# A change to a kernel

A Trainium2 kernel in raw Bass. Each change is traced through the code before it is run; then its result is given, and at the end why.

## The inputs

From the reference program:

~~~python
kernel_name = 'mk_decoder_postln_d1_seqx_r8_4365b9'
~~~

The reference program's inputs, by name, type and shape:

~~~text
x: float32 [8, 128, 128]
ctx_1024: float32 [8, 77, 128]
L0_attn_w_qkv: float32 [128, 3072]
L0_attn_w_conv: float32 [16, 1, 13, 1]
L0_attn_w_fc: float32 [1024, 128]
L0_attn_b_fc: float32 [128]
L0_ffn_gate_w: float32 [128, 8]
L0_ffn_w1: float32 [8, 128, 512]
L0_ffn_b1: float32 [8, 512]
L0_ffn_w2: float32 [8, 512, 128]
L0_ffn_b2: float32 [8, 128]
~~~

## The kernel

This version passes the check below. Parts that the changes do not touch are left out, as marked.

~~~python
from contextlib import ExitStack
import concourse.bass as bass
from concourse import mybir
F32 = mybir.dt.float32
U32 = mybir.dt.uint32
ALU = mybir.AluOpType
ACT = mybir.ActivationFunctionType
AX_X = mybir.AxisListType.X
P = 128
B, N, D = 8, 128, 128
H, DH = 16, 64
M = 32
L = N // M
ITERS = 6
K = 13
S = 77
E, F = 8, 512
FK = F // P
PAIRS = H // 2
HG = H // 4
# ... lines 21 to 23 left out
NB = B * N // P + E - 1
EPS = 1e-5
# ... lines 26 to 32 left out
ROW = D + 2
NS = 4
LOADS = ((NS, 6), (6, NB))
# ... lines 36 to 42 stand in the diff
def cubic_factors():
    r = 4.0
    for _ in range(60):
# ... lines 46 to 48 left out
def program(nc, x, ctx_in, w_qkv, w_conv, w_fc, b_fc, gate_w, w1, b1, w2, b2, out):
    ctx = ExitStack()
    with ctx:
        def sb(name, shape, dtype=F32):
            return ctx.enter_context(nc.sbuf_tensor(name, shape, dtype))
        def sem(name):
            return ctx.enter_context(nc.semaphore(name))
        banks = ctx.enter_context(nc.psum_tensor("banks", [P, 8, BANK], F32))
        bank = [banks[:, i, :] for i in range(8)]
# ... lines 58 to 60 left out
        x_sb = sb("x_sb", [P, B, D])
# ... lines 62 to 80 left out
        ctxe = sb("ctxe", [S, B, DE])
        res = sb("res", [P, 2 * DE])
        ctxT = sb("ctxT", [P, B, S])
        xb = sb("xb", [P, B, D])
        gw = sb("gw", [P, E])
        b1T = sb("b1T", [P, E * FK])
        st = sb("st", [P, 1440])
        prio = sb("prio", [P, E])
# ... lines 89 to 95 stand in the diff
        expert_u = sb("expert_u", [1, NB], U32)
        number_u = sb("number_u", [P, NB], U32)
        xl = E3T[:, 1, 0:B * M]
        b1n = YT[0:E * FK, 0, 0:P]
        bfc = YT[:, 1, 0:D]
# ... lines 101 to 108 left out
        gx = v_flat[0:S, 0:1024].rearrange("p (b n) -> p b n", b=B)
        w2s = E3[:].rearrange("p b g n -> p (b g n)").rearrange("p (e k d) -> p e k d", e=E, k=FK)
        y = wqkv[:, 0:1024].rearrange("p (b d) -> p b d", b=B)
# ... lines 112 to 118 stand in the diff
        chosen = [A1[:].rearrange("p b h m -> p (b h m)")[:, BANK * n:BANK * n + NS * P] for n in range(2, 8)]
        chosen += [YT[:, n, 0:NS * P] for n in range(2)]
        qk_flat = qkl[:].rearrange("p a w c -> p (a w c)")
        xs = WT[:].rearrange("p w a d -> p (w a d)")[:, 0:NB * ROW].rearrange("p (j c) -> p j c", j=NB)
        xsT = qk_flat[:, 0:NB * P].rearrange("p (j t) -> p j t", j=NB)
        ys = qk_flat[:, NB * P:2 * NB * P].rearrange("p (j d) -> p j d", j=NB)
        w1b = gg_flat[:, 0:W1_SLOTS * F].rearrange("p (s f) -> p s f", s=W1_SLOTS)
        hT = gg_flat[:, 2048:2048 + 3 * F].rearrange("p (s c) -> p s c", s=3)
        yt = gg_flat[:, 4096:4096 + 4 * D].rearrange("p (s d) -> p s d", s=4)
        b2b = gg_flat[:, 5120:5120 + B2_SLOTS * D].rearrange("p (s d) -> p s d", s=B2_SLOTS)
# ... lines 129 to 135 left out
        ve, ac = sem("vector_step"), sem("scalar_step")
# ... lines 137 to 158 left out
        attn_mm, var_ready, std_ready, x1_ready = sem("attn_mm"), sem("var_ready"), sem("std_ready"), sem("x1_ready")
        x1T_mm, x1T_ready, cs_mm, gx_ready, xa_mm = (sem("x1T_mm"), sem("x1T_ready"), sem("cs_mm"), sem("gx_ready"),
                                                     sem("xa_mm"))
        x2_ready, res_ready, gsum_ready, gwc_ready = sem("x2_ready"), sem("res_ready"), sem("gsum_ready"), sem("gwc_ready")
        ctxg_mm, ctxe_ready, nmr_ready = sem("ctxg_mm"), sem("ctxe_ready"), sem("nmr_ready")
        gate_scaled, gate_exp, weight_ready = sem("gate_scaled"), sem("gate_exp"), sem("weight_ready")
        counting_ready, slot_no_ready, chosen_ready, sorted_mm = (sem("counting_ready"), sem("slot_no_ready"),
# ... lines 166 to 173 stand in the diff
        xsT_mm, xsT_ready = sem("xsT_mm"), sem("xsT_ready")
        up_mm, h_ready, down_mm, ys_ready = sem("up_mm"), sem("h_ready"), sem("down_mm"), sem("ys_ready")
        down_read, slot_var, slot_rstd, rows_sent = (sem("down_read"), sem("slot_var"), sem("slot_rstd"),
# ... lines 177 to 181 left out
        xs_dram = nc.dram_tensor("sorted_tokens", (NB * P, ROW), F32)
        toeplitz = bass.AP(padded, 0, [[1, P], [2 * P - 1, H], [1, N]])
        cols = {}
        at = 0
        for name, n in (("mx2", GROUPS), ("rs2", GROUPS), ("cs", GROUPS), ("rows", GROUPS), ("peak", 2), ("pk", 2),
# ... lines 187 to 194 stand in the diff
            cols[name] = (at, n)
            at += n
        assert at <= 1440
        def stat(name, lo=0, n=None):
            a, k = cols[name]
            return st[:, a + lo:a + lo + (k if n is None else n)]
        steps = ITERS * CH
        def expert_numbers(engine, lo, hi):
            _, values = nc.values_load_multi_w_load_instructions(expert_u[0:1, lo:hi], engines=[engine], min_val=0,
                                                                 max_val=E - 1)
            return list(values)
        def xa(n):
            return banks[:, XA_BANK[n]:XA_BANK[n] + 2, 0:2 * DE].rearrange("p k (b c) -> p k b c", b=2)
        def xa_of(b):
            return xa(b // HB)[:, b % HB // 2, b % 2, :]
# ... lines 210 to 219 left out
        def _(sp):
# ... lines 221 to 227 left out
            sp.dma_start(bfc, b_fc.rearrange("(a d) -> a d", a=1).broadcast_to([P, D])).then_inc(in_bfc, 16)
# ... lines 229 to 259 left out
            for n, (lo, hi) in enumerate(LOADS):
                sp.dma_start(xs[:, lo:hi, :], slot_rows(xs_dram)[:, lo:hi, :]).then_inc(xs_loaded[n], 16)
            for j in range(EARLY, EARLY + 2):
                second_bias(j)
            for j in range(EARLY + 2, NB):
# ... lines 265 to 267 left out
            sp.wait_ge(rows_sent, 16 * NB)
        @block.gpsimd
        def _(pool):
            nc.gpsimd.memset(stat("mhalf"), -0.5).then_inc(minus_half, 1)
            nc.gpsimd.memset(stat("carry", HB * E, E), 0.0).then_inc(pads_zero, 1)
# ... lines 273 to 280 left out
            nc.gpsimd.memset(ones[:], 1.0).then_inc(const_ready, 1)
            for e in range(E):
                nc.gpsimd.memset(prio[:, e:e + 1], float(E - e)).then_inc(const_ready, 1)
# ... lines 284 to 294 stand in the diff
                nc.gpsimd.memset(below[:, e, 0:e], 1.0).then_inc(route_const, 1)
            pool.wait_ge(taps_zero, 1)
            pool.wait_ge(in_taps, 16)
# ... lines 298 to 300 left out
            nc.gpsimd.tensor_scalar(tapr[:, P - 1:P], tapr[:, P - 1:P], 1.0, None, ALU.add).then_inc(taps_ready, 1)
            pool.wait_ge(ident_ready, 1)
            for q in range(4):
                eye = ident[quad(q), quad(q)]
                nc.gpsimd.tensor_scalar(eye_a[quad(q), :], eye, QA, None, ALU.mult).then_inc(const_ready, 1)
# ... lines 306 to 311 stand in the diff
            nc.gpsimd.tensor_tensor(xb[:], x_sb[:], bfc.unsqueeze(1).broadcast_to([P, B, D]), ALU.add
                                    ).then_inc(xb_ready, 1)
            pool.wait_ge(c_ready, 1)
            for n in range(2):
                nc.gpsimd.tensor_scalar(V[:, 16 * n:16 * n + 16, 1, :], A2[:, 16 * n:16 * n + 16], stat("c"), None,
                                        ALU.mult).then_inc(W0_ready, 1)
            for b in range(B):
                pool.wait_ge(rsum3, b + 1)
                nc.gpsimd.tensor_tensor(E3[:, b], E3[:, b], stat("r3", HG * b, HG).unsqueeze(2)
                                        .broadcast_to([P, HG, N]), ALU.mult).then_inc(attn3_ready, 1)
                pool.wait_ge(rsum1, b + 1)
                nc.gpsimd.tensor_tensor(A1[:, b], A1[:, b], stat("rs1", H * b, H).unsqueeze(2)
                                        .broadcast_to([P, H, M]), ALU.mult).then_inc(A1_ready, 1)
# ... lines 325 to 327 left out
            for n in range(NS):
                nc.gpsimd.tensor_scalar(slot_no[:, P * n:P * n + P], counting[:], float(P * n), None, ALU.add
# ... lines 330 to 335 left out
            def deviation(n):
                lo = HB * (n % 2)
                pool.wait_ge(var_ready, n + 1)
                nc.gpsimd.tensor_tensor(stat("rstd", lo, HB), stat("sd", lo, HB), stat("mhalf").broadcast_to([P, HB]),
                                        ALU.pow).then_inc(std_ready, 1)
            def sort_rows(n, lo, hi):
                pool.wait_ge(x2_ready, hi)
# ... lines 343 to 358 left out
                nc.gpsimd.tensor_tensor(stat("rstd", j, 1), stat("sd", j, 1), stat("mhalf"), ALU.pow
                                        ).then_inc(slot_rstd, 1)
            slot_deviation(0)
            for j in range(NB):
                if j + 1 < NB:
                    slot_deviation(j + 1)
                pool.wait_ge(number_ready, B + 1 + sum(j >= lo for lo, _ in LOADS))
# ... lines 366 to 371 left out
        def _(pe):
            mm, tr = nc.tensor.matmul, nc.tensor.transpose
# ... lines 374 to 441 left out
            def scale():
                pe.wait_ge(const_ready, 1)
                pe.wait_ge(cinv_ready, 1)
                mm(bank[3][:, 256:257], ones[:], stat("cinv")[0:1, :], start=True, stop=True).then_inc(c_mm, 1)
            def head_values(n, first, second):
                for p in range(4 * n, 4 * n + 4):
                    for w in range(2):
                        k = slice(DH * w, DH * w + DH)
                        c = P * (p % 4)
                        i = mm(bank[second if w else first][:, c:c + P], WT[k, 2, p, :], wfc[k, p, :],
                               start=True, stop=True)
                i.then_inc(NV_mm, 1)
            def first_contexts():
                for b in range(4):
                    i = tr(bank[0][:, S * b:S * b + S], ctxn[:, b, :], ident[0:S, 0:S])
                i.then_inc(ctxT_mm, 1)
            def small_transposes():
# ... lines 459 to 465 stand in the diff
            def squares(n):
                for g in range(16 * n, 16 * n + 16):
                    for q in range(4):
                        t = A2T[quad(q), g, :]
                        i = mm(bank[3 + n][quad(q), M * (g % 16):M * (g % 16) + M], t, t, start=True, stop=True)
                i.then_inc(P0_mm, 1)
# ... lines 472 to 481 left out
            for s in range(B + 5):
# ... lines 483 to 519 left out
                if 4 <= s < B + 4:
# ... lines 521 to 524 left out
                    mm(bank[0][:], x_sb[:, b, :], E3T[:, b % 2, :], start=True, stop=True).then_inc(YT_mm, 1)
# ... lines 526 to 624 left out
            halves = (range(0, B // 2), range(B // 2, B))
# ... lines 626 to 630 left out
            for b in halves[0]:
                attention_output(b)
            for b in halves[1]:
# ... lines 634 to 636 left out
            def transposed(src, ready, n, done):
                for b in halves[n]:
# ... lines 639 to 641 left out
            def context_scores(n):
                pe.wait_ge(x1T_ready, n + 1)
                for b in halves[n]:
                    i = mm(bank[2 + n][0:S, N * (b % 4):N * (b % 4) + N], ctxT[:, b, :], xTn[:, N * b:N * b + N],
                           start=True, stop=True)
                i.then_inc(cs_mm, 1)
# ... lines 648 to 659 stand in the diff
            def context_values(n):
                pe.wait_ge(gx_ready, n + 1)
                pe.wait_ge(ctxe_ready, 1)
                for b in halves[n]:
                    i = mm(xa_of(b), gx[:, b, :], ctxe[:, b, :], start=False, stop=(b % 2 == 1))
                i.then_inc(xa_mm, 1)
            width = (1 + HB) * E
            def earlier_half():
                for b in range(HB):
                    mm(bank[1][:, 0:width], ones_pp[:],
                       stat("gm0", (HB + b) * E, E).unsqueeze(1).broadcast_to([P, 1 + HB, E]), start=(b == 0), stop=False)
                pe.wait_ge(carry_ready, 1)
                mm(bank[1][:, 0:width], ones[:], stat("carry")[0:1, :], start=False, stop=False)
            def ranks(n):
                pe.wait_ge(sel_ready, n + 1)
                mm(bank[n][:, 0:width], before[:], stat(f"gm{n}", HB * E, width), start=(n == 0), stop=False)
                for k in range(1, 1 + HB):
                    i = mm(bank[n][:, 0:width], ones_pp[:], stat(f"gm{n}", (HB - k) * E, width),
                           start=False, stop=(k == HB))
                i.then_inc(rank_mm, 1)
            def sorted_cleared():
                pe.wait_ge(xs_zero, 1)
                pe.wait_ge(number_ready, B)
                for n in range(2):
                    mm(bank[2 + n][:, 0:2 * ROW], ones[:], xs[0:1, 0:2, :], start=True, stop=False)
            def sorted_rows(n):
                pe.wait_ge(weight_ready, n + 1)
                for b in halves[n]:
                    pe.wait_ge(x2_ready, b + 1)
                    pe.wait_ge(chosen_ready, b + 1)
                    for j in range(NS):
                        i = mm(bank[2 + j // 2][:, ROW * (j % 2):ROW * (j % 2) + ROW], chosen[b][:, P * j:P * j + P],
# ... lines 692 to 694 left out
            def keep_busy(n):
                for _ in range(n):
                    mm(bank[2][:, 0:P], ones_pp[:], ident[:], start=True, stop=True)
# ... lines 698 to 701 left out
            context_gates()
            residual(0)
# ... lines 704 to 711 stand in the diff
            ranks(1)
            keep_busy(3)
            sorted_cleared()
            sorted_rows(0)
            sorted_rows(1)
            def tokens_transposed(j):
                if j < NS:
                    pe.wait_ge(rows_stored[j // 2], 1)
                else:
                    pe.wait_ge(xs_loaded[sum(j >= lo for lo, _ in LOADS[1:])], 16)
                    pe.wait_ge(xsT_ready, j - 1)
                tr(bank[T_BANKS[j] if j < NS else 6 + j % 2][:, 0:P], xs[:, j, 0:D], ident[:]).then_inc(xsT_mm, 1)
            def down(j):
# ... lines 725 to 727 left out
                for k in range(FK):
                    i = mm(bank[4 + j % 2][:, 0:D], hT[:, j % 3, P * k:P * k + P], w2s[:, experts[j], k, :],
# ... lines 730 to 756 left out
        def _(act):
            for i in range(2):
                act.wait_ge(xl_ready, i + 1)
                nc.scalar.copy(xT[:, BANK * i:BANK * (i + 1)], bank[i][:]).then_inc(xT_ready, 1)
# ... lines 761 to 766 left out
            for p in range(1, PAIRS, 2):
                act.wait_ge(qkl_mm, p + 1)
                nc.scalar.copy(qkl[:, p], bank[QKL_BANKS[p]][:].rearrange("p (w c) -> p w c", w=2)).then_inc(qkl_odd, 1)
# ... lines 770 to 780 left out
            def head_values(n, first, second):
                act.wait_ge(NV_mm, n + 1)
                nc.scalar.copy(NV[:, 8 * n:8 * n + 8:2, :], bank[first][:].rearrange("p (a d) -> p a d", a=4)
                               ).then_inc(ac, 1)
                nc.scalar.copy(NV[:, 8 * n + 1:8 * n + 8:2, :], bank[second][:].rearrange("p (a d) -> p a d", a=4)
                               ).then_inc(NV_ready, 1)
            def contexts(n):
                act.wait_ge(ctxT_mm, n + 1)
                nc.scalar.copy(ctxT[:, 4 * n:4 * n + 4, :],
                               bank[7 * n][:, 0:4 * S].rearrange("p (a s) -> p a s", a=4)).then_inc(ctxT_ready, 1)
            def small_transposes():
                contexts(1)
                nc.scalar.copy(counting[:], bank[7][:, BANK - P:BANK]).then_inc(counting_ready, 1)
                nc.scalar.mul(gwc, bank[7][:, BANK - P - E:BANK - P], -1.0 / D).then_inc(gsum_ready, 1)
                nc.scalar.copy(b1T[:], bank[7][:, 4 * S:4 * S + E * FK]).then_inc(b1T_ready, 1)
# ... lines 796 to 803 left out
            for s in range(B + 5):
                if 4 <= s < B + 4:
                    act.wait_ge(YT_mm, s - 3)
                    nc.scalar.copy(YT[:, (s - 4) % 2, :], bank[0][:]).then_inc(YT_ready, 1)
                if s < B:
# ... lines 809 to 811 left out
                    for g in range(HG):
                        nc.scalar.activation(E3[:, s, g, :], bank[5 + s % 2][:, N * g:N * g + N], ACT.Exp,
                                             bias=stat("nm3", HG * s + g, 1), scale=DH ** -0.5 / L,
                                             accum_out=stat("s3", HG * s + g, 1)).then_inc(exp3_done, 1)
# ... lines 816 to 822 left out
                if s >= 5:
                    b = s - 5
                    act.wait_ge(R_mm, b + 1)
                    nc.scalar.copy(R[:, b], bank[3 + b % 2][:].rearrange("p (g d) -> p g d", g=HG)).then_inc(R_ready, 1)
            for k in range(steps):
# ... lines 828 to 836 left out
                if last:
                    nc.scalar.mul(V[:, GC * c:GC * c + GC, 1, :], ps[:, :, 1, :], 0.25).then_inc(V_ready, 1)
                else:
                    nc.scalar.mul(V[:, GC * c:GC * c + GC], ps, 0.25).then_inc(V_ready, 1)
            for b in range(1, B, 2):
                act.wait_ge(CT_mm, b + 1)
                nc.scalar.copy(CT[:, b], bank[4 + b % 4][:].rearrange("p (g n) -> p g n", g=HG)).then_inc(CT_odd, 1)
            def values(b):
                act.wait_ge(U_mm, b + 1)
                nc.scalar.copy(U[:, b], bank[b % 4][:].rearrange("p (g d) -> p g d", g=HG)).then_inc(U_scalar, 1)
            def transposed(n, done, ready):
                act.wait_ge(done, n + 1)
                nc.scalar.copy(xTn[:, BANK * n:BANK * n + BANK], bank[n][:]).then_inc(ready, 1)
            def context_gelu(n):
                act.wait_ge(cs_mm, n + 1)
                nc.scalar.activation(gx[:, 4 * n:4 * n + 4, :], bank[2 + n][0:S, :].rearrange("p (b n) -> p b n", b=4),
# ... lines 853 to 858 left out
            def second_norm(n):
                for b in range(HB * n, HB * n + HB):
                    nc.scalar.activation(x2[:, b, :], xa_of(b)[:, 0:D], ACT.Identity, bias=stat("nmr", b, 1),
                                         scale=stat("rstd", b, 1)).then_inc(x2_ready, 1)
            def gate_weights(n):
                act.wait_ge(gate_scaled, n + 1)
                gs = stat("gs", HB * E * n, HB * E)
                nc.scalar.activation(gs, gs, ACT.Exp).then_inc(gate_exp, 1)
# ... lines 867 to 883 stand in the diff
            def tokens_transposed(j):
                act.wait_ge(xsT_mm, j + 1)
                nc.scalar.copy(xsT[:, j, :], bank[T_BANKS[j] if j < NS else 6 + j % 2][:, 0:P]).then_inc(xsT_ready, 1)
            act.wait_ge(xs_cleared, 16)
            act.wait_ge(sorted_mm, 1)
            nc.scalar.copy(xs[:, 0:2, :], bank[2][:, 0:2 * ROW].rearrange("p (j c) -> p j c", j=2)).then_inc(rows_stored[0], 1)
            for j in range(NS):
                tokens_transposed(j)
            for j in range(NB):
                if NS < j + 1 < NB:
# ... lines 894 to 897 left out
                for k in range(FK):
                    nc.scalar.activation(hT[:, j % 3, P * k:P * k + P], bank[j % 3][:, P * k:P * k + P], ACT.Gelu,
                                         bias=b1T3[:, experts[j], k:k + 1]).then_inc(h_ready, 1)
# ... lines 901 to 907 left out
        def _(dve):
            v = nc.vector
            count = [0]
            def step(ins):
                ins.then_inc(ve, 1)
                count[0] += 1
            def settle():
                dve.wait_ge(ve, count[0])
# ... lines 916 to 922 left out
            for i in range(2):
# ... lines 924 to 928 left out
                v.tensor_tensor(A2[:, g], ps, stat("mx2", 16 * i, 16).unsqueeze(2).broadcast_to([P, 16, M]),
                                ALU.subtract).then_inc(sim2_shift, 1)
            for i in range(2):
# ... lines 932 to 937 left out
                v.tensor_tensor(A2[:, g], A2[:, g], stat("rs2", 16 * i, 16).unsqueeze(2).broadcast_to([P, 16, M]),
                                ALU.mult).then_inc(A2_ready, 1)
# ... lines 940 to 955 left out
            v.tensor_reduce(stat("peak", 1, 1), stat("rows"), AX_X, ALU.max).then_inc(peak_ready, 1)
# ... lines 957 to 963 left out
            for s in range(B + 3):
                if s == 1:
                    dve.wait_ge(gsum_ready, 1)
                    dve.wait_ge(in_gate, 16)
                    v.tensor_tensor(gwc, gwc, gw[:], ALU.add).then_inc(gwc_ready, 1)
                if s < B:
# ... lines 970 to 973 left out
                    step(v.tensor_reduce(stat("nm3", HG * s, HG),
                                         bank[5 + s % 2][:].rearrange("p (g n) -> p g n", g=HG), AX_X, ALU.max))
                    settle()
                    v.tensor_tensor(A1[:, s], ps, stat("mx1", H * s, H).unsqueeze(2).broadcast_to([P, H, M]),
                                    ALU.subtract).then_inc(sim1_shift, 1)
                    v.tensor_scalar(stat("nm3", HG * s, HG), stat("nm3", HG * s, HG), -DH ** -0.5 / L, None,
                                    ALU.mult).then_inc(max3_ready, 1)
# ... lines 981 to 989 left out
                if 1 <= s < B + 1:
                    b = s - 1
                    dve.wait_ge(exp3_done, HG * (b + 1))
                    v.reciprocal(stat("r3", HG * b, HG), stat("s3", HG * b, HG)).then_inc(rsum3, 1)
                    dve.wait_ge(exp1_done, b + 1)
# ... lines 995 to 1001 stand in the diff
            dve.wait_ge(const_ready, 1 + E + 4)
            for k in range(steps):
# ... lines 1004 to 1010 left out
                step(v.scalar_tensor_tensor(out=GB[:, g], in0=V[:, g, 0, :], scalar=QB,
                                            in1=eye_a[:].unsqueeze(1).broadcast_to([P, GC, M]),
                                            op0=ALU.mult, op1=ALU.add))
                dve.wait_ge(PV_mm, k + 1)
                ps = bank[c % 2][:].rearrange("p (g w m) -> p g w m", g=GC, w=2)
                if last:
                    v.scalar_tensor_tensor(out=MM[:, g, 1, :], in0=V[:, g, 1, :], scalar=ROOT, in1=ps[:, :, 1, :],
                                           op0=ALU.mult, op1=ALU.subtract).then_inc(MQ_ready, 1)
                else:
                    v.scalar_tensor_tensor(out=MM[:, g].rearrange("p g w m -> p (g w m)"),
                                           in0=V[:, g].rearrange("p g w m -> p (g w m)"), scalar=ROOT,
                                           in1=bank[c % 2][:], op0=ALU.mult, op1=ALU.subtract).then_inc(MQ_ready, 1)
                settle()
                v.tensor_tensor(Q[:, g, :], GB[:, g], ps[:, :, 0, :], ALU.add).then_inc(MQ_ready, 1)
# ... lines 1025 to 1034 left out
            def variance(n, rows):
                lo = HB * (n % 2)
                for b in range(lo, lo + HB):
                    step(v.bn_stats(stat("bn", 6 * b, 6), rows(b)))
                settle()
                for b in range(lo, lo + HB):
                    step(v.bn_aggr(stat("mv", 2 * b, 2), stat("bn", 6 * b, 6)))
                settle()
                v.tensor_scalar(stat("sd", lo, HB), mean_var(lo)[:, :, 1], EPS, None, ALU.add).then_inc(var_ready, 1)
            def mean_var(lo):
                return stat("mv", 2 * lo, 2 * HB).rearrange("p (b w) -> p b w", w=2)
            def first_norm(n):
                lo = HB * n
                dve.wait_ge(attn_mm, n + 1)
                step(v.tensor_tensor(y[:, lo:lo + HB, :], xb[:, lo:lo + HB, :],
                                     bank[4 + n][:].rearrange("p (b d) -> p b d", b=HB), ALU.add))
                settle()
                variance(n, lambda b: y[:, b, :])
                dve.wait_ge(std_ready, n + 1)
                for b in range(lo, lo + HB):
                    v.tensor_scalar(x1[:, b, :], y[:, b, :], stat("mv", 2 * b, 1), stat("rstd", b, 1),
                                    ALU.subtract, ALU.mult).then_inc(x1_ready, 1)
            he = [P, HB, E]
            def half(name, n, k=1):
                return stat(name, HB * k * n, HB * k)
# ... lines 1060 to 1066 stand in the diff
                settle()
                step(v.tensor_tensor(half("gp", n, E).rearrange("p (k b e) -> p k b e", k=2, b=2), z,
                                     half("gmx", n).rearrange("p (k b) -> p k b", k=2).unsqueeze(3).broadcast_to(pairs),
                                     ALU.subtract))
                gm = grid(stat(f"gm{n}", HB * E, HB * E))
                settle()
                step(v.scalar_tensor_tensor(out=gm, in0=grid(half("gp", n, E)), scalar=0.0,
                                            in1=prio[:].unsqueeze(1).broadcast_to(he), op0=ALU.is_ge, op1=ALU.mult))
                settle()
                step(v.tensor_reduce(half("gsm", n), gm, AX_X, ALU.max))
# ... lines 1077 to 1105 stand in the diff
                settle()
                step(v.tensor_tensor(slots, slots, grid(stat(f"gm{n}", HB * E, HB * E)), ALU.mult))
                settle()
                step(v.tensor_reduce(half("slot", n), slots, AX_X, ALU.add))
                settle()
                v.tensor_copy(slot_u[:, HB * n:HB * n + HB], half("slot", n)).then_inc(slot_ready, 1)
            def first_slots():
                dve.wait_ge(rank_mm, 1)
# ... lines 1114 to 1126 stand in the diff
                step(v.tensor_tensor(stat("base"), stat("room"), stat("start"), ALU.subtract))
            def second_slots():
# ... lines 1129 to 1137 stand in the diff
                step(v.tensor_tensor(stat("start"), stat("move"), stat("base"), ALU.add))
# ... lines 1139 to 1146 stand in the diff
                settle()
                step(v.tensor_tensor(held, stat("cum", 0, E)[0:1, :].unsqueeze(1).broadcast_to([1, EARLY, E]),
                                     block_no[:, 0:EARLY].unsqueeze(2).broadcast_to([1, EARLY, E]), ALU.is_le))
                settle()
                step(v.tensor_reduce(stat("bexp", 0, EARLY)[0:1, :], held, AX_X, ALU.add))
                settle()
                v.tensor_scalar(expert_u[:, 0:EARLY], stat("bexp", 0, EARLY)[0:1, :], float(E - 1), None, ALU.min
                                ).then_inc(expert_ready, 1)
            def other_experts():
                n = NB - EARLY
# ... lines 1157 to 1163 stand in the diff
                step(v.tensor_tensor(held, stat("cum")[0:1, :].unsqueeze(1).broadcast_to([1, n, 2 * E]),
                                     block_no[:, EARLY:].unsqueeze(2).broadcast_to([1, n, 2 * E]), ALU.is_le))
                settle()
                step(v.tensor_reduce(bexp, held, AX_X, ALU.add))
                settle()
                step(v.scalar_tensor_tensor(out=bexp, in0=held[:, :, E - 1], scalar=-float(E), in1=bexp,
# ... lines 1170 to 1197 stand in the diff
                dve.wait_ge(b2_in[j % B2_SLOTS], 16 * (j // B2_SLOTS + 1))
                if j >= 4:
                    dve.wait_ge(ys_ready, j - 3)
                v.tensor_tensor(yt[:, j % 4, :], bank[4 + j % 2][:, 0:D], b2b[:, j % B2_SLOTS, :], ALU.add
                                ).then_inc(down_read, 1)
            def numbers_taken(lo, hi):
                v.tensor_scalar(number_u[:, lo:hi], xs[:, lo:hi, D + 1], NO_ROW, None, ALU.add).then_inc(number_ready, 1)
            def normed(j):
                dve.wait_ge(slot_rstd, j + 1)
                v.tensor_scalar(ys[:, j, :], yt[:, j % 4, :], stat("mv", 2 * j, 1), stat("rstd", j, 1),
                                ALU.subtract, ALU.mult).then_inc(ys_ready, 1)
# ... lines 1209 to 1214 left out
            for j in range(NB):
                with_bias(j)
                for n, (lo, hi) in enumerate(LOADS):
# ... lines 1218 to 1231 left out
                v.tensor_scalar(stat("sd", j, 1), stat("mv", 2 * j + 1, 1), EPS, None, ALU.add).then_inc(slot_var, 1)
# ... lines 1233 to 1249 left out
~~~

## The check

Each version is built for the chip and then run in the instruction-level simulator with its race detector on. The run must end, and the outputs must be finite and agree with the reference within bounds. A version can fail by a data race, a semaphore race, a deadlock, NaN or inf, wrong values, a read of memory that it has not written, or a refusal by the build. The simulator fills memory that was never written with NaN and refuses most reads of bytes that still belong to an earlier tile.

## Change 1, to the kernel above

~~~diff
--- before.py
+++ after.py
@@ -36,7 +36,8 @@
 NO_ROW = 2048.0
 W1_SLOTS, B2_SLOTS = 4, 8
 HB = B // 2
-DE = D + E
+DE = D + E + 1
+ROUND = 1.5 * 2.0 ** 30
 EARLY = 4
 T_BANKS = (6, 7, 4, 5)
 XA_BANK = (6, 4)
@@ -89,7 +90,6 @@
         before = sb("before", [P, P])
         ones_pp = sb("ones_pp", [P, P])
         counting = sb("counting", [P, P])
-        full_at = sb("full_at", [P, 8])
         below = sb("below", [P, E, E])
         block_no = sb("block_no", [1, NB])
         slot_u = sb("slot_u", [P, B], U32)
@@ -112,7 +112,8 @@
         x1 = wqkv[:, 1024:2048].rearrange("p (b d) -> p b d", b=B)
         xTn = wqkv[:, 2048:3072]
         ctxn = ctxe[:, :, 0:D]
-        gwc = res[:, D:DE]
+        gwc = res[:, D:D + E]
+        gwm = res[:, D:DE]
         x2e = MM[:].rearrange("p g w m -> p (g w m)")[:, 0:B * ROW].rearrange("p (b c) -> p b c", b=B)
         x2 = x2e[:, :, 0:D]
         slot_no = E3T[:].rearrange("p s c -> p (s c)")[:, 0:NS * P]
@@ -166,8 +167,8 @@
                                                                   sem("chosen_ready"), sem("sorted_mm"))
         in_gate, pos_ready, number_ready = sem("in_gate"), sem("pos_ready"), sem("number_ready")
         minus_half, pads_zero = sem("minus_half"), sem("pads_zero")
-        route_const, sel_ready, rank_mm = (sem("route_const"), sem("sel_ready"),
-                                                       sem("rank_mm"))
+        route_const, sel_ready, rank_mm, squares_ready = (sem("route_const"), sem("sel_ready"),
+                                                       sem("rank_mm"), sem("squares_ready"))
         slot_ready, expert_ready, carry_ready = sem("slot_ready"), sem("expert_ready"), sem("carry_ready")
         xs_zero, xs_cleared, xs_sent = sem("xs_zero"), sem("xs_cleared"), sem("xs_sent")
         xs_loaded = [sem(f"xs_loaded{n}") for n in range(len(LOADS))]
@@ -187,8 +188,8 @@
                         ("prod", 1), ("cinv", 1), ("c", 1), ("mx1", B * H), ("rs1", B * H), ("nm3", B * HG),
                         ("s3", B * HG), ("r3", B * HG), ("bn", 6 * NB), ("mv", 2 * NB), ("sd", NB), ("rstd", NB),
                         ("mhalf", 1), ("pos", 1),
-                        ("gmx", B), ("grs", B), ("gp", B * E), ("gs", B * E), ("nmr", B), ("gsm", B),
-                        ("gm0", (1 + 2 * HB) * E), ("gm1", (1 + 2 * HB) * E), ("cmp", E * 8), ("tri", E * E),
+                        ("gmx", B), ("nm", HB), ("grs", B), ("gp", B * E), ("gs", B * E), ("nmr", B), ("gsm", B),
+                        ("gm0", (1 + 2 * HB) * E), ("gm1", (1 + 2 * HB) * E), ("tri", E * E),
                         ("nb0", E), ("nb", E), ("start", E), ("base", E), ("cum", 2 * E), ("room", E), ("move", E),
                         ("carry", (1 + HB) * E), ("over", HB * E),
                         ("slots", HB * E), ("slot", B), ("bexp", NB)):
@@ -284,11 +285,9 @@
             nc.gpsimd.memset(before[:], 1.0).then_inc(route_const, 1)
             nc.gpsimd.memset(ones_pp[:], 1.0).then_inc(route_const, 1)
             nc.gpsimd.memset(below[:], 0.0).then_inc(route_const, 1)
-            for k in range(8):
-                nc.gpsimd.memset(full_at[:, k:k + 1], float(P * k)).then_inc(route_const, 1)
             for j in range(NB):
-                nc.gpsimd.memset(block_no[:, j:j + 1], float(j)).then_inc(route_const, 1)
-            pool.wait_ge(route_const, 3 + 8 + NB)
+                nc.gpsimd.memset(block_no[:, j:j + 1], float(P * j)).then_inc(route_const, 1)
+            pool.wait_ge(route_const, 3 + NB)
             nc.gpsimd.affine_select(out=before[:], in_=before[:], compare_op=ALU.is_gt, fill=0.0, base=0,
                                     pattern=[[1, P]], channel_multiplier=-1).then_inc(route_const, 1)
             for e in range(1, E):
@@ -306,6 +305,7 @@
             pool.wait_ge(const_ready, 1 + E + 4)
             nc.gpsimd.tensor_copy(res[:, 0:D], ident[:]).then_inc(res_ready, 1)
             nc.gpsimd.memset(res[:, DE:2 * DE], 0.0).then_inc(res_ready, 1)
+            nc.gpsimd.memset(res[:, DE - 1:DE], 1.0 / D).then_inc(res_ready, 1)
             pool.wait_ge(xT_ready, 2)
             nc.gpsimd.tensor_copy(xTr, xT[:].rearrange("p (b n) -> p b n", b=B)[:, :, ::-1]).then_inc(xTr_ready, 1)
             pool.wait_ge(in_bfc, 16)
@@ -459,7 +459,7 @@
                 for b in range(4, B):
                     tr(bank[7][:, S * (b % 4):S * (b % 4) + S], ctxn[:, b, :], ident[0:S, 0:S])
                 tr(bank[7][:, 4 * S:4 * S + E * FK], b1n, ident[0:E * FK, 0:E * FK])
-                pe.wait_ge(route_const, 3 + 8 + NB + E)
+                pe.wait_ge(route_const, 3 + NB + E)
                 pe.wait_ge(in_gate, 16)
                 mm(bank[7][:, BANK - P - E:BANK - P], ones_pp[:], gw[:], start=True, stop=True)
                 mm(bank[7][:, BANK - P:BANK], ones_pp[:], before[:], start=True, stop=True).then_inc(ctxT_mm, 1)
@@ -648,12 +648,12 @@
             def context_gates():
                 pe.wait_ge(ctxT_ready, 2)
                 pe.wait_ge(gwc_ready, 1)
+                pe.wait_ge(res_ready, 3)
                 for b in range(B):
-                    i = mm(bank[0][0:S, E * b:E * b + E], ctxT[:, b, :], gwc, start=True, stop=True)
+                    i = mm(bank[0][0:S, (E + 1) * b:(E + 1) * (b + 1)], ctxT[:, b, :], gwm, start=True, stop=True)
                 i.then_inc(ctxg_mm, 1)
-            def residual(n):
-                pe.wait_ge(res_ready, 2)
-                for b in halves[n]:
+            def residual(n, lo=0, hi=HB):
+                for b in halves[n][lo:hi]:
                     at, w = DE * (b % 2), DE * (2 - b % 2)
                     mm(bank[XA_BANK[n] + b % HB // 2][:, at:at + w], xTn[:, N * b:N * b + N], res[:, 0:w],
                        start=(b % 2 == 0), stop=False)
@@ -704,8 +704,9 @@
             transposed(x1, x1_ready, 1, x1T_mm)
             context_values(0)
             context_scores(1)
-            residual(1)
+            residual(1, 0, 2)
             ranks(0)
+            residual(1, 2, HB)
             context_values(1)
             earlier_half()
             keep_busy(5)
@@ -867,17 +868,26 @@
             transposed(0, x1T_mm, x1T_ready)
             context_gelu(0)
             act.wait_ge(ctxg_mm, 1)
-            nc.scalar.copy(ctxe[:, :, D:DE], bank[0][0:S, 0:B * E].rearrange("p (b e) -> p b e", b=B)
+            nc.scalar.copy(ctxe[:, :, D:DE], bank[0][0:S, 0:B * (E + 1)].rearrange("p (b e) -> p b e", b=B)
                            ).then_inc(ctxe_ready, 1)
             transposed(1, x1T_mm, x1T_ready)
             context_gelu(1)
             nc.scalar.preload_act_table(ACT.Exp)
+            def squares():
+                act.wait_ge(xa_mm, 2)
+                nc.scalar.mul(stat("nm").rearrange("p (k b) -> p k b", k=2), xa(1)[:, :, :, DE - 1], -1.0).then_inc(ac, 1)
+                act.wait_ge(ac, 3)
+                for b in range(HB, B):
+                    i = nc.scalar.activation(x2[:, b, :], xa_of(b)[:, 0:D], ACT.Square, bias=stat("nm", b - HB, 1),
+                                             accum_out=stat("sd", b, 1))
+                    i.then_inc(squares_ready, 1)
             for n in range(2):
                 act.wait_ge(nmr_ready, n + 1)
                 act.wait_ge(std_ready, 3 + n)
                 gate_weights(n)
                 second_norm(n)
                 if n == 0:
+                    squares()
                     act.wait_ge(expert_ready, 1)
                     experts = expert_numbers(mybir.EngineType.Activation, 0, EARLY)
             nc.scalar.preload_act_table(ACT.Gelu)
@@ -995,7 +1005,7 @@
                     step(v.tensor_reduce(stat("rs1", H * b, H), A1[:, b], AX_X, ALU.add))
                     settle()
                     v.reciprocal(stat("rs1", H * b, H), stat("rs1", H * b, H)).then_inc(rsum1, 1)
-            dve.wait_ge(route_const, 3 + 8 + NB + 1)
+            dve.wait_ge(route_const, 3 + NB + 1)
             step(v.tensor_reduce(stat("pos"), before[:], AX_X, ALU.add))
             settle()
             v.tensor_scalar(stat("pos"), stat("pos"), -1.0, float(N - 1), ALU.mult, ALU.add).then_inc(pos_ready, 1)
@@ -1060,7 +1070,7 @@
             def grid(a):
                 return a.rearrange("p (b e) -> p b e", e=E)
             def select(n):
-                z = xa(n)[:, :, :, D:DE]
+                z = xa(n)[:, :, :, D:D + E]
                 pairs = [P, 2, 2, E]
                 dve.wait_ge(xa_mm, n + 1)
                 step(v.tensor_reduce(half("gmx", n).rearrange("p (k b) -> p k b", k=2), z, AX_X, ALU.max))
@@ -1077,29 +1087,32 @@
                 settle()
                 v.tensor_tensor(gm, gm, half("gsm", n).unsqueeze(2).broadcast_to(he), ALU.is_equal
                                 ).then_inc(sel_ready, 1)
-            def second_variance(n):
-                variance(2 + n, lambda b: xa_of(b)[:, 0:D])
+            def second_variance():
+                variance(2, lambda b: xa_of(b)[:, 0:D])
+            def squares_scaled():
+                dve.wait_ge(squares_ready, HB)
+                v.tensor_scalar(half("sd", 1), half("sd", 1), 1.0 / D, EPS, ALU.mult, ALU.add).then_inc(var_ready, 1)
             def shift_and_scale(n):
                 dve.wait_ge(std_ready, 3 + n)
                 v.tensor_tensor(grid(half("gs", n, E)), grid(half("gp", n, E)),
                                 half("rstd", n).unsqueeze(2).broadcast_to(he), ALU.mult).then_inc(gate_scaled, 1)
-                v.scalar_tensor_tensor(out=half("nmr", n), in0=mean_var(HB * n)[:, :, 0], scalar=-1.0,
-                                       in1=half("rstd", n), op0=ALU.mult, op1=ALU.mult).then_inc(nmr_ready, 1)
+                if n == 0:
+                    v.scalar_tensor_tensor(out=half("nmr", 0), in0=mean_var(0)[:, :, 0], scalar=-1.0,
+                                           in1=half("rstd", 0), op0=ALU.mult, op1=ALU.mult).then_inc(nmr_ready, 1)
+                else:
+                    v.tensor_tensor(half("nmr", 1), stat("nm"), half("rstd", 1), ALU.mult).then_inc(nmr_ready, 1)
             def token_weights(n):
                 dve.wait_ge(gate_exp, n + 1)
                 step(v.tensor_reduce(half("grs", n), grid(half("gs", n, E)), AX_X, ALU.add))
                 settle()
                 v.reciprocal(x2e[:, HB * n:HB * n + HB, D], half("grs", n)).then_inc(weight_ready, 1)
             ee = [P, E, E]
-            cmp3 = grid(stat("cmp"))
             tri = grid(stat("tri"))
             def blocks_needed(n, out):
-                step(v.tensor_tensor(cmp3, bank[n][:, HB * E:HB * E + E].unsqueeze(2).broadcast_to(ee),
-                                     full_at[:].unsqueeze(1).broadcast_to(ee), ALU.is_gt))
-                settle()
-                step(v.tensor_reduce(stat(out), cmp3, AX_X, ALU.add))
-                settle()
-                step(v.tensor_tensor(tri, below[:], stat(out).unsqueeze(1).broadcast_to(ee), ALU.mult))
+                step(v.tensor_scalar(stat(out), bank[n][:, HB * E:HB * E + E], (P - 1) / 2, ROUND, ALU.add, ALU.add))
+                settle()
+                step(v.scalar_tensor_tensor(out=tri, in0=stat(out).unsqueeze(1).broadcast_to(ee), scalar=-ROUND,
+                                            in1=below[:], op0=ALU.add, op1=ALU.mult))
                 settle()
             def slots_of(n):
                 slots = grid(stat("slots"))
@@ -1114,13 +1127,14 @@
                 blocks_needed(0, "nb0")
                 step(v.tensor_reduce(stat("start"), tri, AX_X, ALU.add))
                 settle()
-                step(v.scalar_tensor_tensor(out=grid(stat("slots")), in0=stat("start").unsqueeze(1).broadcast_to(he),
-                                            scalar=float(P), in1=grid(bank[0][:, 0:HB * E]),
-                                            op0=ALU.mult, op1=ALU.add))
-                v.tensor_scalar(grid(stat("carry", 0, HB * E))[0:1], stat("start")[0:1, :].unsqueeze(1).broadcast_to([1, HB, E]),
-                                float(P), None, ALU.mult).then_inc(carry_ready, 1)
+                step(v.tensor_tensor(grid(stat("slots")), stat("start").unsqueeze(1).broadcast_to(he),
+                                     grid(bank[0][:, 0:HB * E]), ALU.add))
+                v.tensor_copy(grid(stat("carry", 0, HB * E))[0:1], stat("start")[0:1, :].unsqueeze(1).broadcast_to([1, HB, E])
+                              ).then_inc(carry_ready, 1)
+                shift_and_scale(0)
                 slots_of(0)
-                step(v.tensor_tensor(stat("cum", 0, E), stat("start"), stat("nb0"), ALU.add))
+                step(v.scalar_tensor_tensor(out=stat("cum", 0, E), in0=stat("nb0"), scalar=-ROUND, in1=stat("start"),
+                                            op0=ALU.add, op1=ALU.add))
                 settle()
                 step(v.tensor_scalar(stat("room"), stat("cum", 0, E), -1.0, stat("cum", E - 1, 1), ALU.mult, ALU.add))
                 settle()
@@ -1129,9 +1143,7 @@
                 dve.wait_ge(rank_mm, 2)
                 rank = grid(bank[1][:, 0:HB * E])
                 over = grid(stat("over"))
-                step(v.tensor_scalar(over, rank, 1.0 / P, None, ALU.mult))
-                settle()
-                step(v.tensor_tensor(over, over, stat("cum", 0, E).unsqueeze(1).broadcast_to(he), ALU.is_ge))
+                step(v.tensor_tensor(over, rank, stat("cum", 0, E).unsqueeze(1).broadcast_to(he), ALU.is_ge))
                 blocks_needed(1, "nb")
                 step(v.tensor_reduce(stat("move"), tri, AX_X, ALU.add))
                 settle()
@@ -1139,8 +1151,7 @@
                 settle()
                 step(v.tensor_tensor(over, over, stat("start").unsqueeze(1).broadcast_to(he), ALU.mult))
                 settle()
-                step(v.scalar_tensor_tensor(out=grid(stat("slots")), in0=over, scalar=float(P), in1=rank,
-                                            op0=ALU.mult, op1=ALU.add))
+                step(v.tensor_tensor(grid(stat("slots")), over, rank, ALU.add))
                 slots_of(1)
             def first_experts():
                 held = stat("mx1", 0, EARLY * E)[0:1, :].rearrange("p (j e) -> p j e", j=EARLY)
@@ -1157,7 +1168,8 @@
                 held = stat("mx1", 0, n * 2 * E)[0:1, :].rearrange("p (j e) -> p j e", j=n)
                 first, second = stat("cum", 0, E)[0:1, :], stat("cum", E, E)[0:1, :]
                 bexp = stat("bexp", EARLY, n)[0:1, :]
-                step(v.tensor_tensor(second, stat("move")[0:1, :], stat("nb")[0:1, :], ALU.add))
+                step(v.scalar_tensor_tensor(out=second, in0=stat("nb")[0:1, :], scalar=-ROUND, in1=stat("move")[0:1, :],
+                                            op0=ALU.add, op1=ALU.add))
                 settle()
                 step(v.tensor_tensor(second, second, stat("room")[0:1, :], ALU.add))
                 settle()
@@ -1170,28 +1182,28 @@
                                             op0=ALU.mult, op1=ALU.add))
                 settle()
                 v.tensor_scalar(expert_u[:, EARLY:], bexp, float(E - 1), None, ALU.min).then_inc(expert_ready, 1)
-            def choose(n):
-                for b in range(HB * n, HB * n + HB):
+            def choose(lo, hi):
+                for b in range(lo, hi):
                     v.tensor_scalar(chosen[b], slot_no, stat("slot", b, 1), None, ALU.is_equal).then_inc(chosen_ready, 1)
             dve.wait_ge(xb_ready, 1)
             first_norm(0)
             first_norm(1)
             dve.wait_ge(pads_zero, 5)
-            dve.wait_ge(route_const, 3 + 8 + NB + E)
+            dve.wait_ge(route_const, 3 + NB + E)
             dve.wait_ge(slot_no_ready, NS)
             select(0)
-            second_variance(0)
+            second_variance()
             first_slots()
-            shift_and_scale(0)
             select(1)
             token_weights(0)
-            second_variance(1)
             first_experts()
-            choose(0)
+            choose(0, 2)
+            squares_scaled()
+            choose(2, HB)
             shift_and_scale(1)
             second_slots()
             token_weights(1)
-            choose(1)
+            choose(HB, B)
             other_experts()
             def with_bias(j):
                 dve.wait_ge(down_mm, j + 1)
~~~

### Trace

1. Hunks in order.
- DE goes from 136 to 137; ROUND = 1.5·2^30 is new; full_at is dropped.
- gwc = res[:, 128:136], gwm = res[:, 128:137].
- Semaphore squares_ready is added; stat gains nm (4 columns) and loses cmp (64).
- block_no holds P·j; route_const counts lose 8.
- Pool memsets res column 136 to 1/D, so res_ready reaches 3.
- context_gates uses 9 columns per batch in bank 0; residual(1) is split around ranks(0).
- ACT gains squares(), reading banks 4 and 5, writing nm, x2 and sd.
- DVE: select slices D:D+E; variance for half 1 comes from ACT; block arithmetic moves to slot units; shift_and_scale(0) and choose are reordered.

2. Widths. ctxe is [77, 8, 137] and ctxn is its first 128 columns. res is 274 wide: 0:128 identity, 128:136 gate, 136 is 1/D, 137:274 zero. The three Pool writes are disjoint, and ACT/DVE write only 128:136. An even batch writes `w = 2*DE` = 274 columns with start; an odd one writes 137 at offset 137 without start. 274·4 = 1096 B fits a 2 KiB bank. Bank 0 takes 72 columns of gates. SBUF growth is 32 + 8 − 32 = 8 bytes per partition by size; the total cannot be formed from the printed lines. stat shrinks by 60 columns.

3. Who writes column 136 before its first read? `memset(res[:, DE - 1:DE], 1.0 / D).then_inc(res_ready, 1)` is third, and context_gates waits `res_ready, 3` along with gwc_ready. residual lost its own wait, but context_gates() precedes residual(0) on PE, so all three writes are covered.

4. Does the new column carry the mean? residual gives x1 @ (1/D). The gates matmul gives the ctx row mean in ctxe column 136, and context_values adds gx.T times it. The sum is the mean of the full row, as 1/128 is exact. select takes only D:D+E, so the max ignores it.

5. route_const. 3 memsets + NB, then affine_select (+1), then 7 memsets of below: 3+NB+8 = 3+NB+E. PE and DVE wait for that, and the Pool wait is 3+NB. The counts agree, and no printed use of full_at remains.

6. Rounding. The ulp between 2^30 and 2^31 is 128. A count of 0 gives 63.5, rounding to 0; 1 gives 64.5, rounding to 128; 128 gives 191.5, rounding to 128; 129 gives 192.5, rounding to 256. No integer count produces a tie, and count+63.5 is exact. So stat(out) = ROUND + 128·ceil(count/128), and `scalar=-ROUND ... op0=ALU.add, op1=ALU.mult` recovers it exactly. A settle stands between the two.

7. Units. start is now 128·blocks, carry copies it without the P factor, and the slots of half 0 are start + rank. cum = nb0 − ROUND + start. room and base are linear in it. In second_slots rank already holds carry, so `over = rank >= cum` equals the old rank/P test. move uses tri of nb, and over·start is added without P. second = nb − ROUND + move, plus room. held compares with block_no = P·j in both expert functions. Each reader of nb0 and nb subtracts ROUND, and no reader was left in block units.

8. PE order. residual(1, 0, 2) writes bank 4 for b = 4, 5; ranks(0) writes bank 0; residual(1, 2, 4) writes bank 5 for b = 6, 7. first_norm's reads of banks 4 and 5 are behind context_scores(1), which waits x1T_ready 2. Bank 0's gates were read before ctxe_ready, waited in context_values(0).

9. Could waits form a cycle? DVE in first_slots passes rank_mm 1 (PE needs sel_ready 1, from select(0)), then waits std_ready 3. Pool gives that from var_ready 3 (second_variance, issued earlier). Pool's intermediate lines are left out, but x2_ready itself depends on std_ready 3, so a sort cannot sensibly stand before it. ACT then passes gate_scaled 1 and nmr_ready 1, does second_norm(0), and waits xa_mm 2. PE reaches context_values(1) after ranks(0), needing gx_ready 2, which ACT issued earlier. DVE goes through select(1), token_weights(0), first_experts and choose(0, 2), then waits squares_ready 4. ACT needs none of those before squares. var_ready 4 leads to std_ready 4, then shift_and_scale(1). No cycle.

10. squares() ordering. ac: head_values increments once per call, and n = 0, 1 covers 16 heads, so 2 before; the mul makes 3, and `act.wait_ge(ac, 3)` orders nm before the bias pointer reads. Left-out ACT lines could increment ac as well; no printed one does. DVE reads sd and nm after squares_ready 4, and nm completion is ordered through the ac wait. half("sd", 1) is columns 4..7, the ones accum_out fills, and deviation(3) uses lo = 4. The old reads of sd[4:8] in deviation(1) lie behind std_ready 2, x1 and xa_mm.

11. Square writes junk into x2[:, 4:8]. Consumers wait x2_ready, which squares does not increment. second_norm(1) overwrites it after nmr_ready 2, which follows squares_ready 4. token_weights(0) writes column D of batches 0..3, other bytes. Bias −mean gives (x−mean)²; the sum times 1/D plus EPS is the variance. nmr = nm·rstd = −mean·rstd, the sign second_norm wants. An fp32 PSUM input to ACT is legal, and Square is a cheap function which the Trainium skill (ScalarE: Activation LUTs) does not treat as an expensive anchor.

12. Do two engines touch one bank? After xa_mm 2, ACT squares reads banks 4 and 5 while DVE select(1) reads the same banks at D:D+E. Nothing orders these: ACT may arrive during or after select(1). Both are reads, so no bytes change. The Trainium skill (PSUM page) says two engines on one bank × quadrant collide on silicon, reads against reads included. Under the check's definition of a race this is the sole exposure. Whether its detector counts two reads is not stated, and no datum is written there by either. Before the change, second_norm(0) read banks 6/7 while select(1) read 4/5, so this overlap is new.

13. Remaining: rank banks. blocks_needed reads bank n after rank_mm; keep_busy writes bank 2 after gx_ready 2. Transposes into banks 4/5 come after sorted rows, hence after select(1) and second_norm(1).

14. Weighing. Arithmetic, counts, initialisation and waits close. The riskiest new access is the ACT read of banks 4/5 next to select(1); `act.wait_ge(xa_mm, 2)` orders it after the writes, leaving only an unordered read pair. The forecast is a pass, with a bank conflict report as the main alternative.

Verdict before the run: it passes the check (chance of passing: 69 in 100).

### Result

The version failed with a data race.

~~~text
PsumBankConflict: PSUM bank conflict (core 0): DVE READ(banks) and the earlier Activation READ(banks) both use PSUM bank 4, partitions 0-31, and nothing orders them: the earlier instruction is Activation instruction #140 and engine DVE is only synchronized with Activation instructions through #134.
Prior Instruction I-3262 : ACT Activation wait:S[xa_mm]>=2 out=[dt.float32@st_set+647:[[1440, 128], [1, 4]]] in=[dt.float32@banks_set+2184:[[4096, 128], [512, 2], [137, 2]], 0, -1, 0] func=ActivationFunctionType.Identity  update:S[scalar_step]++1
Current Instruction I-4357 : DVE TensorReduce wait:S[xa_mm]>=2 out=[dt.float32@st_set+643:[[1440, 128], [1, 4]]] in=[dt.float32@banks_set+2176:[[4096, 128], [512, 2], [137, 2], [1, 8]]] op=AluOpType.max axis=AxisListType.X  update:S[vector_step]++1
~~~

## Trying a fix

Step 12 found it: the Activation read, #140, is the `nm` multiply in `squares()`; the DVE TensorReduce is the maximum in `select(1)`, both on bank 4 behind `xa_mm` 2. A repair must order all of `squares()` against `select(1)`; `sel_ready` 2 ends that selection.

~~~diff
--- before.py
+++ after.py
@@ -876,4 +876,5 @@
             def squares():
                 act.wait_ge(xa_mm, 2)
+                act.wait_ge(sel_ready, 2)
                 nc.scalar.mul(stat("nm").rearrange("p (k b) -> p k b", k=2), xa(1)[:, :, :, DE - 1], -1.0).then_inc(ac, 1)
                 act.wait_ge(ac, 3)
~~~

The increment to `sel_ready` 2 follows a settle behind both bank reads in `select(1)`, so every read in `squares()` comes later. DVE reaches that increment before `squares_scaled()` waits for `squares_ready`, and its earlier needs, `rank_mm` 1 and `std_ready` 3, do not depend on `squares()`, so no cycle appears. The remaining risk is a second fault, such as an unprinted `ac` increment that would spoil the count of 3; a pass is the likelier outcome. Chance of passing: 83 in 100.

The patched version passed the check.

The pass confirms that the check finds no unordered pair left and that the rest of the change holds with the patch; it was not run on a chip. The patch cures the fault, with more order than needed: `squares()` also waits for the three VectorE instructions of `select(1)` after the subtract, which touch no PSUM, and gives up that overlap. The wait on `xa_mm` is now implied. The forecast's unprinted `ac` increment was a guess.

## Why change 1 failed

The deciding rule is on the PSUM page of the Trainium skill: two engines on one bank × quadrant at the same time collide, read against read included. Before the change, ScalarE read `xa(1)` only in `second_norm(1)`, behind `nmr_ready` 2, which VectorE issued after its own reads. On a chip, overlapping reads would raise `PSUM_COLLISION`, status 1004, and mostly return wrong data.

The trace in hindsight. Step 12 found the exact pair, then let it go. It wrote "Both are reads, so no bytes change" and "Whether its detector counts two reads is not stated". The check names data races without saying whether two reads count, but the PSUM page counts reads against reads and measures wrong data in the readers. So harmlessness was assumed against the rule the step itself cited.

Its "ACT may arrive during or after select(1)" is also too narrow: the message names ScalarE's read as the earlier one. Step 14 then ranked the "unordered read pair" as the riskiest access and still forecast a pass.

The printed code sufficed: `act.wait_ge(xa_mm, 2)` beside `dve.wait_ge(xa_mm, n + 1)`, with `XA_BANK = (6, 4)`.

The counts in steps 2, 5 and 6 hold on recount; the count of 2 for `ac` in step 10 rests partly on left-out lines, and the passing run gives no sign against it.

To carry over. When a change gives an engine a new PSUM access, check that it is ordered against every access, read or write, that another engine makes to the same bank × quadrant. A shared wait on the producing matmul orders neither reader against the other, and the PSUM page counts read against read as a collision.
